# Transformer layer: layer norm, causal attention, routed expert feed-forward

A Trainium2 kernel in raw Bass, and a series of changes to it. Each change is traced through the code, then its result is given.

The kernel runs one layer on five engine programs ordered only by counting semaphores. After a layer norm, the loop over head pairs walks 20 groups per head: the tensor engine forms scores in `st`, the scalar engine exponentiates into `prob`, gpsimd or the vector engine computes the low part `p_lo`, and `p_times_v` follows `LAG` groups later. Background tasks (projections, row maxima and the shift for the next head, and the output projection of finished blocks) are placed by `background` in one list that all engines follow; they pass through the two `bg` banks, counted by `bg_ready` and `bg_drained`. Operands are split into high and low parts so that three matmuls approximate one full-precision product. A second layer norm, a router and nine expert passes then reuse the attention buffers.

## The inputs

The reference program's inputs, by name, type and shape:

~~~text
L0_attn_x: float32 [1, 2048, 128]
L0_attn_qkv_w: float32 [128, 16, 192]
L0_attn_qkv_b: float32 [16, 192]
L0_attn_out_w: float32 [16, 64, 128]
L0_attn_out_b: float32 [128]
L0_ffn_gate_w: float32 [8, 128]
L0_ffn_expert_gate: float32 [8, 352, 128]
L0_ffn_expert_up: float32 [8, 352, 128]
L0_ffn_expert_down: float32 [8, 128, 352]
L0_ffn_shared_gate: float32 [352, 128]
L0_ffn_shared_up: float32 [352, 128]
L0_ffn_shared_down: float32 [128, 352]
~~~

## The kernel

This version passes the check below. Parts that the changes do not touch are left out, as marked.

~~~python
from contextlib import ExitStack
import concourse.bass as bass
from concourse import mybir
F32, F32R = mybir.dt.float32, mybir.dt.float32r
F16, BF16, U32 = mybir.dt.float16, mybir.dt.bfloat16, mybir.dt.uint32
ALU, ACT = mybir.AluOpType, mybir.ActivationFunctionType
AX_X = mybir.AxisListType.X
P = 128
T = 2048
BLK = 512
NB = T // BLK
NT = T // P
H, D = 16, 64
PAIRS = H // 2
VW = 2 * D + 1
GROUPS = [(b, p) for b in range(NB) for p in range(2 * (b + 1))]
NG = len(GROUPS)
PRING, STRING, BGRING, QKRING = 5, 2, 2, 4
LAG = 3
EPS = 1e-5
NEG = -1.0e30
P_SCALE_LN = 2.772588722239781
F, FC = 352, 3
EXPERTS = 8
SHARED = EXPERTS
STEPS = NB * FC
HRING = 4
FLAG = 3
V_SLOTS = (5, 7, 9, 11)
MAX_FROM, MAX_TO, SHIFT_SLOT = 3, 18, 18
def ends_block(n):
    b, p = GROUPS[n]
    return p == 2 * b + 1
def spread(units, tasks):
    if not units:
        return list(tasks)
    order, done = [], 0
    for k, unit in enumerate(units):
        order.append(unit)
        upto = -(-len(tasks) * (k + 1) // len(units))
        order += tasks[done:upto]
        done = upto
    return order
SUB_ON_DVE = (0, 2, 4, 7, 10, 13, 17)
def sub_on_pool(n):
    return n not in SUB_ON_DVE
def vector_room(n):
    room = 1.6 if ends_block(n) else 2.6
    room -= 0.0 if sub_on_pool((n - 1) % NG) else 0.9
    room -= 0.5 if ends_block((n - LAG - 1) % NG) else 0.0
    room -= 0.3 if n in V_SLOTS else 0.0
    room -= 0.6 if n <= 4 else 0.0
    return max(room, 0.1)
def background(s, first, last):
    slots = [[] for _ in range(NG)]
    if not (last and s == 1):
        for k in range(4):
            slots[k].append(("qk", k))
            slots[V_SLOTS[k]].append(("v", k))
        chunks = [("max", t, c) for t in range(NT) for c in range((t + 4) // 4)]
        share = [vector_room(n) for n in range(MAX_FROM, MAX_TO)]
        room, n = 0.0, MAX_FROM - 1
        for task in chunks:
            while room < 0.5:
                n += 1
                room += len(chunks) * share[n - MAX_FROM] / sum(share)
            slots[n].append(task)
            room -= 1.0
        slots[SHIFT_SLOT].append(("shift",))
    if s == 0 and not first:
        slots[4].append(("att_t", 3))
        slots[7].append(("att_y", 3))
    if s == 1:
        for b, n in ((0, 6), (1, 10), (2, 16)):
            slots[n].append(("att_t", b))
            slots[n + 3].append(("att_y", b))
    return slots
def count(slots):
    return sum(map(len, slots))
PROLOGUE = sum((s for s in background(1, False, False)), [])
PROLOGUE = [t for t in PROLOGUE if not t[0].startswith("att")]
N_FIRST = count(background(0, True, False)) + count(background(1, True, False))
N_LOOP = count(background(0, False, False)) + count(background(1, False, False))
N_LAST = count(background(0, False, True)) + count(background(1, False, True))
TAIL = [("att_t", 3), ("att_y", 3)]
BG_TOTAL = len(PROLOGUE) + N_FIRST + N_LOOP * (PAIRS - 2) + N_LAST + len(TAIL)
assert N_LOOP % BGRING == 0
def bg_base(i, first):
    return len(PROLOGUE) if first else (i - 1) * N_LOOP + (len(PROLOGUE) + N_FIRST)
def bg_bank(k_static):
    return k_static % BGRING
def wait(eng, sem, value):
    if not isinstance(value, int) or value > 0:
        eng.wait_ge(sem, value)
def layer_kernel(nc, x_t, qkv_w, qk_bias_in, v_bias, out_w, out_bias, gate_w_t, ffn_w, out_t):
    ctx = ExitStack()
    with ctx:
        def sb(name, shape, dtype):
            return ctx.enter_context(nc.sbuf_tensor(name, shape, dtype))
        def psum(name, shape, dtype):
            return ctx.enter_context(nc.psum_tensor(name, shape, dtype))
        def sem(name):
            return ctx.enter_context(nc.semaphore(name))
# ... lines 104 to 116 left out
        row_max = sb("row_max", [P, NT, NB], F32)
        neg_max = sb("neg_max", [P, NT], F32)
        shift_row = sb("shift_row", [NT, P], F32R)
        std = sb("std", [P, NT], F32)
        rstd = sb("rstd", [P, NT], F32)
        attn = sb("attn", [P, NT, 2 * D], F32)
        qk32 = sb("qk32", [P, QKRING, BLK], F32)
        pv32 = sb("pv32", [P, 4, VW], F32)
        pv_sum = sb("pv_sum", [P, 4, D], F32)
        att32 = sb("att32", [P, BLK], F32)
        rden = sb("rden", [P, 4, 1], F32)
        att_hi = sb("att_hi", [P, BLK], F32R)
        att_lo = sb("att_lo", [P, BLK], F32R)
# ... lines 130 to 154 left out
        wsum = sb("wsum", [P, NT, 1], F32)
        iota8 = sb("iota8", [P, 1, EXPERTS], F32)
        hot = sb("hot", [P, 2, NT, EXPERTS], F32)
        comb = sb("comb", [P, NT, EXPERTS], F32)
        xw32 = sb("xw32", [P, 2, BLK], F32)
        e_raw = [sb(f"e_raw{s}", [P, 3 * FC * P], F32) for s in range(2)]
        h_lo = sb("h_lo", [P, HRING, BLK], F32R)
        sq = prob[:, 0:2, :].rearrange("p a b -> p (a b)")
        pflat = prob[:, :, :].rearrange("p a b -> p (a b)")
        silu = [pflat[:, k * BLK:(k + 1) * BLK] for k in range(HRING)]
        h32 = [pflat[:, (HRING + k) * BLK:(HRING + k + 1) * BLK] for k in range(HRING)]
        e_hi, e_lo = k_hi_one, q_lo_shift
        h_hi = [t[:, 3 * FC * P:3 * FC * P + BLK] for t in e_hi + e_lo]
        xw_hi, xw_lo = q_hihi, k_lohi
        w_tok = attn[:, :, :].rearrange("p a b -> p (a b)")
        comb_t = w_tok[0:EXPERTS, :]
        comb_dram = nc.dram_tensor("comb_dram", [EXPERTS, T], F32, kind="Internal").ap()
        st = psum("st", [P, STRING, 2, BLK], F32)
        bg = psum("bg", [P, BGRING, BLK], F32)
# ... lines 174 to 202 left out
        e_landed = [sem(f"e_landed{s}") for s in range(2)]
        w_tok_landed, xw_ready, xw_hi_ready, xw_lo_ready = sem("w_tok_landed"), sem("xw_ready"), sem("xw_hi_ready"), sem("xw_lo_ready")
        e_hi_ready, e_lo_ready = sem("e_hi_ready"), sem("e_lo_ready")
        gu_ready, silu_done, h_ready = sem("gu_ready"), sem("silu_done"), sem("h_ready")
        h_hi_ready, h_lo_ready, down_done = sem("h_hi_ready"), sem("h_lo_ready"), sem("down_done")
        out_copied_act, out_copied_dve, out_stored = sem("out_copied_act"), sem("out_copied_dve"), sem("out_stored")
        N_CONST = 8
        pool_per_head = sum(sub_on_pool(n) for n in range(NG))
        dve_per_head = NG - pool_per_head
        def lo_sem(G_head, n):
            if sub_on_pool(n):
                return lo_pool, G_head * pool_per_head + sum(sub_on_pool(k) for k in range(n + 1))
            return lo_dve, G_head * dve_per_head + sum(not sub_on_pool(k) for k in range(n + 1))
        def columns(n):
            b, p = GROUPS[n]
            return (256 if p == 2 * b + 1 else 0), BLK
        def blk(b):
            return slice(b * BLK, (b + 1) * BLK)
        def tile(t):
            return slice(t * P, (t + 1) * P)
        def max_width(t, c):
            return min(BLK, P * (t + 1) - BLK * c)
        def v_quad(slot, q, lo, hi):
            return v_parts[slot][:, 4 * q:4 * q + 4, lo:hi]
        def pairs(eng, body):
            body(0, True, False)
            with eng.Fori(1, PAIRS - 1) as i:
                body(i, False, False)
            body(PAIRS - 1, False, True)
# ... lines 232 to 235 left out
                body(j * 2 + 2, 1, False, False)
            body(7, 0, False, False)
            body(8, 1, False, True)
        block = ctx.enter_context(nc.Block())
        @block.sync
        def _(sp):
            def head_weights(h, s):
                hs = bass.ds(h, 1)
                sp.dma_start(w_raw[s][:], qkv_w[:, hs, :].rearrange("e h d -> e (h d)")).then_inc(head_w_landed[s], 16)
                sp.dma_start(qk_bias[s][:], qk_bias_in[hs, :, :].rearrange("o p c -> (o p) c")).then_inc(head_w_landed[s], 16)
                sp.dma_start(vb[s][:], v_bias[hs, :].broadcast_to([P, D])).then_inc(head_w_landed[s], 16)
            for b in range(NB):
                sp.dma_start(res[:, blk(b)], x_t[:, blk(b)]).then_inc(x_landed[b], 16)
            head_weights(0, 0)
            sp.dma_start(obias[:], out_bias).then_inc(small_landed, 16)
            sp.dma_start(gate_w[:], gate_w_t).then_inc(small_landed, 16)
            def dup_and_shift(h, s, shift_count):
                for b in range(NB):
                    sp.wait_ge(qk_hi_ready, h * NB + b + 1)
                    sp.dma_start(q_hihi[s][D:P, blk(b)].bitcast(F32), q_hihi[s][0:D, blk(b)].bitcast(F32)
                                 ).then_inc(q_dup_landed[b], 16)
                sp.dma_start(k_hi_one[s][0:D, :].bitcast(F32), k_lohi[s][D:P, :].bitcast(F32)).then_inc(k_dup_landed, 16)
                sp.wait_ge(bg_drained, shift_count)
                sp.dma_start(q_lo_shift[s][D:D + 1, :].bitcast(F32),
                             shift_row[:, :].bitcast(F32)).then_inc(shift_landed, 16)
            head_weights(1, 1)
            dup_and_shift(0, 0, len(PROLOGUE))
            def body(i, first, last):
                base = bg_base(i, first)
                for s in range(2):
                    h = i * 2 + s
                    tasks = sum(background(s, first, last), [])
                    sp.wait_ge(st_ready, h * NG + 1)
                    if s == 0:
                        wait(sp, wo_lo_ready, i)
                        sp.dma_start(wo_raw[:], out_w[bass.ds(i * P, P), :]).then_inc(wo_landed, 16)
                    if not last:
                        head_weights(h + 2, s)
                    if not (last and s == 1):
                        dup_and_shift(h + 1, 1 - s, base + tasks.index(("shift",)) + 1)
                    base = base + len(tasks)
            pairs(sp, body)
            def expert_weights(p, s, expert):
                sp.dma_start(e_raw[s][:], ffn_w[bass.ds(expert, 1), :, :].rearrange("o p w -> (o p) w")
                             ).then_inc(e_landed[s], 16)
            expert_weights(0, 1, SHARED)
            expert_weights(1, 0, 0)
            sp.wait_ge(comb_t_copied, 4)
            sp.dma_start(comb_dram, comb_t).then_inc(comb_stored, 16)
            sp.wait_ge(comb_stored, 16)
            def body(p, s, first, last):
                if last:
                    return
                if not first:
                    sp.wait_ge(xw_ready, p * NB)
                sp.dma_start(w_tok[:], comb_dram[bass.ds(p, 1), :].broadcast_to([P, T])
                             ).then_inc(w_tok_landed, 16)
                if isinstance(p, int) and p >= 7:
                    return
                sp.wait_ge(e_hi_ready, p + 1)
                sp.wait_ge(e_lo_ready, p + 1)
                expert_weights(p + 2, s, p + 1)
            passes(sp, body)
            for b in range(NB):
                done = (out_copied_act, out_copied_dve)[b % 2]
                sp.wait_ge(done, b // 2 + 1)
                sp.dma_start(out_t[:, blk(b)], xn[:, blk(b)]).then_inc(out_stored, 16)
            sp.wait_ge(out_stored, 16 * NB)
        @block.gpsimd
        def _(pool):
            nc.gpsimd.memset(ones_mean[:], 1.0 / P).then_inc(ones_ready, 1)
            nc.gpsimd.memset(ident[:], 0.0).then_inc(pool_self, 1)
            pool.wait_ge(pool_self, 1)
            nc.gpsimd.affine_select(out=ident[:], in_=ident[:], compare_op=ALU.not_equal, fill=1.0, base=0,
                                    pattern=[[-1, P]], channel_multiplier=1).then_inc(ones_ready, 1)
            nc.gpsimd.memset(eps[:], EPS).then_inc(eps_ready, 1)
            nc.gpsimd.memset(p_bias[:], P_SCALE_LN).then_inc(consts, 1)
            nc.gpsimd.memset(ident_bf[:], 0.0).then_inc(pool_self, 1)
            nc.gpsimd.memset(mask_rows[:], 0.0).then_inc(pool_self, 1)
            nc.gpsimd.memset(mask_cols[:], 0.0).then_inc(pool_self, 1)
            pool.wait_ge(pool_self, 4)
            nc.gpsimd.affine_select(out=ident_bf[:], in_=ident_bf[:], compare_op=ALU.not_equal, fill=1.0, base=0,
                                    pattern=[[-1, P]], channel_multiplier=1).then_inc(consts, 1)
            nc.gpsimd.affine_select(out=mask_rows[:], in_=mask_rows[:], compare_op=ALU.is_ge, fill=NEG, base=0,
                                    pattern=[[-1, P]], channel_multiplier=1).then_inc(consts, 1)
            nc.gpsimd.affine_select(out=mask_cols[:], in_=mask_cols[:], compare_op=ALU.is_ge, fill=NEG, base=0,
                                    pattern=[[1, P]], channel_multiplier=-1).then_inc(consts, 1)
            for s in range(2):
                nc.gpsimd.memset(v_parts[s][:, :, D:D + 1], 1.0).then_inc(consts, 1)
            nc.gpsimd.memset(row_max[:], -3.0e38).then_inc(consts, 1)
            nc.gpsimd.iota(iota8[:, 0, :], pattern=[[1, EXPERTS]], base=0, channel_multiplier=0,
                           allow_small_or_imprecise_dtypes=True).then_inc(consts, 1)
            pool.wait_ge(small_landed, 32)
            pool.wait_ge(ln_centered, NB)
            nc.gpsimd.tensor_scalar(res[:], res[:], obias[:, 0:1], None, ALU.add).then_inc(res_ready, 1)
            def v_low(h, s, q):
                pool.wait_ge(v_hi_ready, h * 4 + q + 1)
                nc.gpsimd.tensor_tensor(v_quad(s, q, D + 1, VW), v32[:, q % 2], v_quad(s, q, 0, D),
                                        ALU.subtract).then_inc(v_lo_ready, 1)
            def background_task(task, k, h, s, pair):
                if task[0] == "qk":
                    b = task[1]
                    pool.wait_ge(qk_hi_ready, h * NB + b + 1)
                    nc.gpsimd.tensor_tensor(q_lo_shift[s][0:D, blk(b)], qk32[0:D, b % QKRING], q_hihi[s][0:D, blk(b)],
                                            ALU.subtract).then_inc(q_lo_ready, 1)
                elif task[0] == "v":
                    v_low(h, s, task[1])
                elif task[0] == "att_t":
                    pool.wait_ge(att_hi_ready, pair * NB + task[1] + 1)
                    nc.gpsimd.tensor_tensor(att_lo[:], att32[:], att_hi[:], ALU.subtract).then_inc(att_lo_ready, 1)
            for task in PROLOGUE:
                background_task(task, None, 0, 0, None)
            def p_low(h, n):
                G = h * NG + n
# ... lines 350 to 354 left out
                o = p_lo[:, ring].rearrange("p (k c) -> p k c", k=2)[:, :, lo:hi]
                nc.gpsimd.tensor_tensor(o, a, b, ALU.subtract).then_inc(lo_pool, 1)
            def normalise(h, s, n):
                b = GROUPS[n][0]
                B = h * NB + b
# ... lines 360 to 365 left out
            def body(i, first, last):
                for s in range(2):
                    h = i * 2 + s
                    slots = background(s, first, last)
                    for n in range(NG):
                        m = (n - LAG - 1) % NG
                        if ends_block(m) and not (first and s == 0 and m > n):
                            normalise(h if m < n else h - 1, s if m < n else 1 - s, m)
                        for task in slots[n]:
                            if task[0] == "v":
                                background_task(task, None, h + 1, 1 - s, i if s else i - 1)
                        if sub_on_pool(n):
                            p_low(h, n)
                        for task in slots[n - 1] if n else []:
                            if task[0] in ("att_t", "qk"):
                                background_task(task, None, h + 1, 1 - s, i if s else i - 1)
# ... lines 382 to 385 left out
        def _(act):
# ... lines 387 to 390 left out
            def layer_norm(turn):
                for b in range(NB):
                    act.wait_ge(ln_centered, turn * NB + b + 1)
                    nc.scalar.activation(sq[:, blk(b)], xn[:, blk(b)], ACT.Square).then_inc(ln_sq, 1)
                    if b:
                        deviation(turn, b - 1)
                deviation(turn, NB - 1)
                for b in range(NB):
                    act.wait_ge(xn_ready, turn * NB + b + 1)
                    nc.scalar.copy(xn_hi[:, blk(b)], xn[:, blk(b)]).then_inc(xn_hi_ready, 1)
            def split_head_weights(h, s, landed):
                act.wait_ge(head_w_landed[s], landed)
                nc.scalar.copy(w_hi[s][:], w_raw[s][:, 0:2 * D]).then_inc(w_hi_ready, 1)
            def background_task(task, k, bank, h, s):
                if task[0] == "qk":
                    b = task[1]
                    act.wait_ge(bg_drained, k + 1)
                    nc.scalar.copy(q_hihi[s][0:D, blk(b)], qk32[0:D, b % QKRING])
                    nc.scalar.copy(k_lohi[s][D:P, blk(b)], qk32[D:P, b % QKRING]).then_inc(qk_hi_ready, 1)
                elif task[0] == "v":
                    q = task[1]
                    act.wait_ge(bg_drained, k + 1)
                    nc.scalar.copy(v_quad(s, q, 0, D), v32[:, q % 2]).then_inc(v_hi_ready, 1)
                elif task[0] == "att_t":
                    act.wait_ge(bg_drained, k + 1)
                    nc.scalar.copy(att_hi[:], att32[:]).then_inc(att_hi_ready, 1)
            def exps(h, n):
                G = h * NG + n
                lo, hi = columns(n)
                act.wait_ge(st_ready, G + 1)
                wait(act, p_used, G - PRING + 1)
                src = st[:, n % STRING, :, lo:hi]
                o32 = prob[:, n % PRING].rearrange("p (k c) -> p k c", k=2)[:, :, lo:hi]
# ... lines 424 to 428 left out
            layer_norm(0)
            act.wait_ge(consts, N_CONST)
            for k, task in enumerate(PROLOGUE):
                background_task(task, k, bg_bank(k), 0, 0)
            split_head_weights(1, 1, 48)
            def body(i, first, last):
                base, at = bg_base(i, first), bg_base(0 if first else 1, first)
                late = None
                for s in range(2):
                    h = i * 2 + s
                    slots = background(s, first, last)
                    for n in range(NG):
                        exps(h, n)
                        for task in slots[n]:
                            if task[0] == "att_t":
                                late = (task, base, bg_bank(at), h + 1, 1 - s)
                            else:
                                background_task(task, base, bg_bank(at), h + 1, 1 - s)
                            base, at = base + 1, at + 1
                        if late and not any(t[0] == "att_t" for t in slots[n]):
                            background_task(*late)
                            late = None
                        if n == 10 and not last:
                            split_head_weights(h + 2, s, (i + 2) * 48)
                        if n == 10 and s == 0:
                            act.wait_ge(wo_landed, i * 16 + 16)
                            wait(act, bg_drained, base)
                            nc.scalar.copy(wo_hi[:], wo_raw[:]).then_inc(wo_hi_ready, 1)
            pairs(act, body)
            k = BG_TOTAL - 2
# ... lines 459 to 462 left out
            for b in range(NB):
                act.wait_ge(comb_t_ready, 1)
                nc.scalar.copy(comb_t[:, blk(b)], mean_bank[b][0:EXPERTS, :]).then_inc(comb_t_copied, 1)
            def expert_hi(p, s, landed):
                act.wait_ge(e_landed[s], landed)
                nc.scalar.copy(e_hi[s][:, 0:3 * FC * P], e_raw[s][:]).then_inc(e_hi_ready, 1)
            def hidden_hi(Q, q):
                act.wait_ge(h_ready, Q + 1)
                wait(act, down_done, Q - HRING + 1)
                nc.scalar.copy(h_hi[q % HRING], h32[q % HRING]).then_inc(h_hi_ready, 1)
            expert_hi(0, 1, 16)
            def body(p, s, first, last):
                for q in range(STEPS):
                    Q = p * STEPS + q
                    act.wait_ge(gu_ready, Q + 1)
                    nc.scalar.activation(silu[q % HRING], st[:, q % 2, 0, :], ACT.Silu).then_inc(silu_done, 1)
                    if not (first and q == 0):
                        hidden_hi(Q - 1, (q - 1) % STEPS)
                    if last:
                        continue
                    if q == 2:
                        wait(act, down_done, p * STEPS)
                        expert_hi(p + 1, 1 - s, e_count(p, s))
                    if 3 <= q < 3 + NB:
                        b = q - 3
                        act.wait_ge(xw_ready, p * NB + b + 1)
                        nc.scalar.copy(xw_hi[1 - s][:, blk(b)], xw32[:, b % 2]).then_inc(xw_hi_ready, 1)
            def e_count(p, s):
                return (p + 1) * 8 + 16 if s == 0 else (p + 2) * 8
            passes(act, body)
            hidden_hi(9 * STEPS - 1, STEPS - 1)
            for b in (0, 2):
                act.wait_ge(down_done, 8 * STEPS + FC * (b + 1))
                nc.scalar.copy(xn[:, blk(b)], y_bank[b]).then_inc(out_copied_act, 1)
        @block.vector
        def _(dve):
            def normal(turn, b):
                dve.wait_ge(ln_spread, turn * NB + b + 1)
                nc.vector.tensor_tensor(xn[:, blk(b)], xn[:, blk(b)], mean_bank[b], ALU.mult).then_inc(xn_ready, 1)
                if b:
                    low_part(turn, b - 1)
# ... lines 504 to 507 left out
            def layer_norm(turn):
                for b in range(NB):
                    if turn == 0:
                        dve.wait_ge(x_landed[b], 16)
                    dve.wait_ge(ln_mean, turn * NB + b + 1)
                    nc.vector.tensor_tensor(xn[:, blk(b)], res[:, blk(b)], mean_bank[b], ALU.subtract
                                            ).then_inc(ln_centered, 1)
                for b in range(NB):
                    dve.wait_ge(ln_std, turn * NB + b + 1)
                    nc.vector.reciprocal(rstd[:, 4 * b:4 * b + 4], std[:, 4 * b:4 * b + 4]).then_inc(ln_rstd, 1)
                    if b:
                        normal(turn, b - 1)
                normal(turn, NB - 1)
                low_part(turn, NB - 1)
            def split_head_weights(h, s):
                dve.wait_ge(w_hi_ready, h + 1)
                nc.vector.tensor_tensor(w_lo[s][:], w_raw[s][:, 0:2 * D], w_hi[s][:], ALU.subtract
                                        ).then_inc(w_lo_ready, 1)
            def background_task(task, k, bank, h, s, maxes, att):
                dve.wait_ge(bg_ready, k + 1)
                if task[0] == "qk":
                    b = task[1]
                    wait(dve, q_lo_ready, h * NB + b - QKRING + 1)
                    wait(dve, k_lo_ready, h * NB + b - QKRING + 1)
                    nc.vector.tensor_scalar(qk32[:, b % QKRING], bg[:, bank], qk_bias[s][:, 0:1], None, ALU.add
                                            ).then_inc(bg_drained, 1)
                elif task[0] == "v":
                    q = task[1]
                    wait(dve, v_lo_ready, h * 4 + q - 1)
                    nc.vector.tensor_tensor(v32[:, q % 2], bg[:, bank].rearrange("p (r c) -> p r c", r=4)[:, :, D:P],
                                            vb[s][:].unsqueeze(1).broadcast_to([P, 4, D]), ALU.add
                                            ).then_inc(bg_drained, 1)
                elif task[0] == "max":
                    t, c = task[1:]
                    nc.vector.tensor_reduce(row_max[:, t, c:c + 1], bg[:, bank, 0:max_width(t, c)], AX_X,
                                            ALU.max).then_inc(bg_drained, 1)
                    if (t, c) == (NT - 1, NB - 1):
                        dve.wait_ge(bg_drained, k + 1)
                        nc.vector.tensor_reduce(neg_max[:], row_max[:], AX_X, ALU.max, negate=True
                                                ).then_inc(neg_max_ready, 1)
                elif task[0] == "shift":
                    wait(dve, shift_landed, h * 16)
                    nc.vector.tensor_copy(shift_row[:], bg[0:NT, bank, 0:P]).then_inc(bg_drained, 1)
                elif task[0] == "att_t":
                    wait(dve, att_lo_ready, att * NB + task[1])
                    nc.vector.tensor_copy(att32[:], bg[:, bank]).then_inc(bg_drained, 1)
                elif task[0] == "att_y":
                    b = task[1]
                    nc.vector.tensor_tensor(res[:, blk(b)], res[:, blk(b)], bg[:, bank], ALU.add
                                            ).then_inc(bg_drained, 1)
            def p_low(h, n, k):
                lo, hi = columns(n)
                if k == 0:
                    dve.wait_ge(exp_done, h * NG + n + 1)
                cols = slice(k * BLK + lo, k * BLK + hi)
                ring = n % PRING
                low = nc.vector.tensor_tensor(p_lo[:, ring, cols], prob[:, ring, cols], p_hi[:, ring, cols],
                                              ALU.subtract)
                if k == 1:
                    low.then_inc(lo_dve, 1)
            def key_low(h, s, b):
                dve.wait_ge(qk_hi_ready, h * NB + b + 1)
                nc.vector.tensor_tensor(k_lohi[s][0:D, blk(b)], qk32[D:P, b % QKRING], k_lohi[s][D:P, blk(b)],
                                        ALU.subtract).then_inc(k_lo_ready, 1)
            def evacuate(h, n, s):
                b = GROUPS[n][0]
                B = h * NB + b
                wait(dve, attn_ready, B)
                dve.wait_ge(p_used, h * NG + n + 1)
                nc.vector.tensor_copy(pv32[:].rearrange("p (a j) c -> p a j c", a=2), pv4).then_inc(pv_drained, 1)
                dve.wait_ge(pv_drained, B + 1)
                nc.vector.reciprocal(rden[:], pv32[:, :, D:D + 1]).then_inc(rden_ready, 1)
            nc.vector.memset(k_hi_one[0][D:D + 1, :].bitcast(F32), 1.0).then_inc(one_rows, 1)
            layer_norm(0)
            split_head_weights(0, 0)
            dve.wait_ge(consts, N_CONST)
            for k, task in enumerate(PROLOGUE):
                background_task(task, k, bg_bank(k), 0, 0, None, None)
                if k and PROLOGUE[k - 1][0] == "qk":
                    key_low(0, 0, PROLOGUE[k - 1][1])
            nc.vector.memset(k_hi_one[1][D:D + 1, :].bitcast(F32), 1.0).then_inc(one_rows, 1)
            split_head_weights(1, 1)
            dve.wait_ge(res_ready, 1)
            def body(i, first, last):
                base, at = bg_base(i, first), bg_base(0 if first else 1, first)
                for s in range(2):
                    h = i * 2 + s
                    slots = background(s, first, last)
                    for n in range(NG):
                        m = (n - LAG - 1) % NG
                        if ends_block(m) and not (first and s == 0 and m > n):
                            evacuate(h if m < n else h - 1, m, s if m < n else 1 - s)
                        m = (n - 1) % NG
                        units = []
                        if not sub_on_pool(m) and not (first and s == 0 and n == 0):
                            units = [(p_low, h if n else h - 1, m, k) for k in range(2)]
                        for item in spread(units, slots[n]):
                            if callable(item[0]):
                                item[0](*item[1:])
                                continue
                            background_task(item, base, bg_bank(at), h + 1, 1 - s, None, i if s else i - 1)
                            base, at = base + 1, at + 1
                        for task in slots[n - 1] if n else []:
                            if task[0] == "qk":
                                key_low(h + 1, 1 - s, task[1])
                        if n == 10 and not last:
                            split_head_weights(h + 2, s)
                        if n == 10 and s == 0:
                            dve.wait_ge(wo_hi_ready, i + 1)
                            nc.vector.tensor_tensor(wo_lo[:], wo_raw[:], wo_hi[:], ALU.subtract
                                                    ).then_inc(wo_lo_ready, 1)
# ... lines 619 to 626 left out
            def own(ins):
                steps[0] += 1
                ins.then_inc(router, 1)
                dve.wait_ge(router, steps[0])
            dve.wait_ge(logits_ready, 1)
            logits = st[:, 0, 0, 0:NT * EXPERTS].rearrange("p (t e) -> p t e", e=EXPERTS)
            nc.vector.tensor_reduce(lg_max[:, :, 0], logits, AX_X, ALU.max).then_inc(router_max, 1)
            dve.wait_ge(router_max, 1)
            own(nc.vector.tensor_tensor(lg[:], logits, lg_max[:].broadcast_to([P, NT, EXPERTS]), ALU.subtract))
# ... lines 636 to 650 left out
            for r in range(2):
                own(nc.vector.tensor_tensor(hot[:, r], iota8[:].broadcast_to([P, NT, EXPERTS]),
                                            top_atf[:, :, r:r + 1].broadcast_to([P, NT, EXPERTS]), ALU.is_equal))
                own(nc.vector.tensor_tensor(hot[:, r], hot[:, r],
                                            top_w[:, :, r:r + 1].broadcast_to([P, NT, EXPERTS]), ALU.mult))
            nc.vector.tensor_tensor(comb[:], hot[:, 0], hot[:, 1], ALU.add).then_inc(comb_ready, 1)
            def expert_lo(p, s):
                dve.wait_ge(e_hi_ready, p + 1)
                nc.vector.tensor_tensor(e_lo[s][:, 0:3 * FC * P], e_raw[s][:], e_hi[s][:, 0:3 * FC * P],
                                        ALU.subtract).then_inc(e_lo_ready, 1)
            def hidden_lo(Q, q):
                dve.wait_ge(h_hi_ready, Q + 1)
                nc.vector.tensor_tensor(h_lo[:, q % HRING], h32[q % HRING], h_hi[q % HRING],
                                        ALU.subtract).then_inc(h_lo_ready, 1)
            def weighted_input(p, b):
                if b == 0:
                    dve.wait_ge(w_tok_landed, p * 16 + 16)
                wait(dve, xw_lo_ready, p * NB + b - 1)
                nc.vector.tensor_tensor(xw32[:, b % 2], xn[:, blk(b)], w_tok[:, blk(b)], ALU.mult
                                        ).then_inc(xw_ready, 1)
# ... lines 671 to 675 left out
            def body(p, s, first, last):
                for q in range(STEPS):
                    Q = p * STEPS + q
                    dve.wait_ge(silu_done, Q + 1)
                    nc.vector.tensor_tensor(h32[q % HRING], silu[q % HRING], st[:, q % 2, 1, :], ALU.mult
                                            ).then_inc(h_ready, 1)
                    if not (first and q == 0):
                        hidden_lo(Q - 1, (q - 1) % STEPS)
                    if last:
                        continue
                    if q == 3:
                        expert_lo(p + 1, 1 - s)
                    if 4 <= q < 4 + NB:
                        weighted_lo(p, 1 - s, q - 4)
                    if 2 <= q < 2 + NB:
                        weighted_input(p, q - 2)
            passes(dve, body)
            hidden_lo(9 * STEPS - 1, STEPS - 1)
            for b in (1, 3):
                dve.wait_ge(down_done, 8 * STEPS + FC * (b + 1))
                nc.vector.tensor_copy(xn[:, blk(b)], y_bank[b]).then_inc(out_copied_dve, 1)
        @block.tensor
        def _(pe):
            def mm3(out, w_hi_ap, w_lo_ap, x_hi_ap, x_lo_ap, start, stop, skip=False):
                nc.tensor.matmul(out, w_hi_ap, x_hi_ap, start=start, stop=False, skip_group_check=skip)
                nc.tensor.matmul(out, w_hi_ap, x_lo_ap, start=False, stop=False, skip_group_check=skip)
                return nc.tensor.matmul(out, w_lo_ap, x_hi_ap, start=False, stop=stop, skip_group_check=skip)
            def layer_norm(turn):
                for b in range(NB):
                    if turn == 0:
                        pe.wait_ge(x_landed[b], 16)
                    nc.tensor.matmul(mean_bank[b], ones_mean[:], res[:, blk(b)], start=True, stop=True
                                     ).then_inc(ln_mean, 1)
                for b in range(NB):
                    pe.wait_ge(ln_sq, turn * NB + b + 1)
                    for t in range(4):
                        mm = nc.tensor.matmul(y_bank[b][:, t:t + 1], sq[:, tile(4 * b + t)], ones_mean[:, 0:1],
                                              start=True, stop=True)
                    mm.then_inc(ln_var, 1)
                for b in range(NB):
                    pe.wait_ge(ln_rstd, turn * NB + b + 1)
                    for t in range(4 * b, 4 * b + 4):
                        mm = nc.tensor.matmul(mean_bank[b][:, tile(t % 4)], rstd[:, t:t + 1].broadcast_to([P, P]),
                                              ident[:], start=True, stop=True)
                    mm.then_inc(ln_spread, 1)
            def background_task(task, k, bank, h, s, pair):
                wait(pe, bg_drained, k - BGRING + 1)
                if task[0] == "qk":
# ... lines 724 to 747 left out
                elif task[0] == "shift":
                    pe.wait_ge(neg_max_ready, h + 1)
                    nc.tensor.transpose(bg[0:NT, bank, 0:P], neg_max[:], ident[:]).then_inc(bg_ready, 1)
                elif task[0] == "att_t":
                    b = task[1]
# ... lines 753 to 756 left out
                elif task[0] == "att_y":
                    pe.wait_ge(wo_lo_ready, pair + 1)
                    pe.wait_ge(att_lo_ready, pair * NB + task[1] + 1)
                    mm3(bg[:, bank], wo_hi[:], wo_lo[:], att_hi[:], att_lo[:], True, True).then_inc(bg_ready, 1)
            def scores(h, s, n, k):
                G = h * NG + n
                b, p = GROUPS[n]
                lo, hi = columns(n)
                if k == 0:
                    wait(pe, exp_done, G - STRING + 1)
                if k == 0 and n == 0:
                    pe.wait_ge(shift_landed, h * 16 + 16)
                    pe.wait_ge(q_lo_ready, h * NB + NB)
                    pe.wait_ge(k_dup_landed, h * 16 + 16)
                kt = 2 * p + k
# ... lines 772 to 783 left out
            def p_times_v(h, s, n, k):
                b, p = GROUPS[n]
                if k == 0:
                    if n == 0:
                        pe.wait_ge(v_lo_ready, h * 4 + 4)
                    if p == 0:
                        wait(pe, pv_drained, h * NB + b)
                    pe.wait_ge(*lo_sem(h, n))
                kt = 2 * p + k
# ... lines 793 to 798 left out
                                          start=False, stop=(kt == 4 * b + j), skip_group_check=True)
                if k == 1:
                    mm.then_inc(p_used, 1)
            pe.wait_ge(ones_ready, 2)
            layer_norm(0)
            pe.wait_ge(xn_lo_ready, NB)
            pe.wait_ge(consts, N_CONST)
            for k, task in enumerate(PROLOGUE):
                background_task(task, k, bg_bank(k), 0, 0, None)
            def body(i, first, last):
                base, at = bg_base(i, first), bg_base(0 if first else 1, first)
                for s in range(2):
                    h = i * 2 + s
                    slots = background(s, first, last)
                    for n in range(NG):
                        m = (n - LAG) % NG
                        units = [(scores, h, s, n, 0), (scores, h, s, n, 1)]
                        if m < n:
                            units += [(p_times_v, h, s, m, 0), (p_times_v, h, s, m, 1)]
                        elif not (first and s == 0):
                            units += [(p_times_v, h - 1, 1 - s, m, 0), (p_times_v, h - 1, 1 - s, m, 1)]
                        for item in spread(units, slots[n]):
                            if callable(item[0]):
                                item[0](*item[1:])
                                continue
                            background_task(item, base, bg_bank(at), h + 1, 1 - s, i if s else i - 1)
                            base, at = base + 1, at + 1
            pe.wait_ge(one_rows, 2)
            pairs(pe, body)
            for n in range(NG - LAG, NG):
                for k in range(2):
                    p_times_v(H - 1, 1, n, k)
            for k, task in zip((BG_TOTAL - 2, BG_TOTAL - 1), TAIL):
                background_task(task, k, bg_bank(k), None, None, PAIRS - 1)
# ... lines 833 to 845 left out
            pe.wait_ge(xn_lo_ready, 2 * NB)
            pe.wait_ge(comb_t_copied, NB)
            def down(Q, s, q, final):
                b, c = divmod(q, FC)
                d = slice((2 * FC + c) * P, (2 * FC + c + 1) * P)
                pe.wait_ge(h_lo_ready, Q + 1)
                mm3(y_bank[b], e_hi[s][:, d], e_lo[s][:, d], h_hi[q % HRING], h_lo[:, q % HRING],
                    False, final and c == FC - 1, skip=True).then_inc(down_done, 1)
            def body(p, s, first, last):
                pe.wait_ge(e_lo_ready, p + 1)
                for q in range(STEPS):
                    Q = p * STEPS + q
                    b, c = divmod(q, FC)
                    wait(pe, h_ready, Q - 1)
                    g = slice(c * P, (c + 1) * P)
                    u = slice((FC + c) * P, (FC + c + 1) * P)
                    if not first and c == 0:
                        pe.wait_ge(xw_lo_ready, (p - 1) * NB + b + 1)
                    up_hi, up_lo = (xn_hi, xn_lo) if first else (xw_hi[s], xw_lo[s])
                    mm3(st[:, q % 2, 0, :], e_hi[s][:, g], e_lo[s][:, g], xn_hi[:, blk(b)], xn_lo[:, blk(b)],
                        True, True)
                    mm3(st[:, q % 2, 1, :], e_hi[s][:, u], e_lo[s][:, u], up_hi[:, blk(b)], up_lo[:, blk(b)],
                        True, True).then_inc(gu_ready, 1)
                    m = (q - FLAG) % STEPS
                    if m < q:
                        down(Q - FLAG, s, m, last)
                    elif not first:
                        down(Q - FLAG, 1 - s, m, False)
# ... lines 874 to 876 left out
def kernel(L0_attn_x, L0_attn_qkv_w, L0_attn_qkv_b, L0_attn_out_w, L0_attn_out_b, L0_ffn_gate_w,
# ... lines 878 to 882 left out
    def rows(*parts):
        return np.concatenate([np.asarray(p) for p in parts], axis=0)
# ... lines 885 to 907 left out
    args = [nc.dram_tensor(n, a.shape, mybir.dt.from_np(a.dtype), kind="ExternalInput").ap()
            for n, a in arrays.items()]
    args.append(nc.dram_tensor("out_t", (P, T), F32, kind="ExternalOutput").ap())
# ... lines 911 to 914 left out
~~~

## The check

Each version is built for the chip and then run in the instruction-level simulator with its race detector on. The run must end, and the outputs must be finite and agree with the reference within bounds. A version can fail by a data race (a PSUM bank conflict among them), a semaphore race, a deadlock, NaN or inf, wrong values, a read of memory that it has not written, or a refusal by the build. The simulator fills memory that was never written with NaN and refuses most reads of bytes that still belong to an earlier tile.

## Change 1, to the kernel above

~~~diff
--- before.py
+++ after.py
@@ -15,7 +15,7 @@
 VW = 2 * D + 1
 GROUPS = [(b, p) for b in range(NB) for p in range(2 * (b + 1))]
 NG = len(GROUPS)
-PRING, STRING, BGRING, QKRING = 5, 2, 2, 4
+PRING, STRING, BGRING = 4, 2, 2
 LAG = 3
 EPS = 1e-5
 NEG = -1.0e30
@@ -44,13 +44,6 @@
 SUB_ON_DVE = (0, 2, 4, 7, 10, 13, 17)
 def sub_on_pool(n):
     return n not in SUB_ON_DVE
-def vector_room(n):
-    room = 1.6 if ends_block(n) else 2.6
-    room -= 0.0 if sub_on_pool((n - 1) % NG) else 0.9
-    room -= 0.5 if ends_block((n - LAG - 1) % NG) else 0.0
-    room -= 0.3 if n in V_SLOTS else 0.0
-    room -= 0.6 if n <= 4 else 0.0
-    return max(room, 0.1)
 def background(s, first, last):
     slots = [[] for _ in range(NG)]
     if not (last and s == 1):
@@ -58,7 +51,7 @@
             slots[k].append(("qk", k))
             slots[V_SLOTS[k]].append(("v", k))
         chunks = [("max", t, c) for t in range(NT) for c in range((t + 4) // 4)]
-        share = [vector_room(n) for n in range(MAX_FROM, MAX_TO)]
+        share = [0.6 if ends_block(n) else 1.0 for n in range(MAX_FROM, MAX_TO)]
         room, n = 0.0, MAX_FROM - 1
         for task in chunks:
             while room < 0.5:
@@ -120,7 +113,7 @@
         std = sb("std", [P, NT], F32)
         rstd = sb("rstd", [P, NT], F32)
         attn = sb("attn", [P, NT, 2 * D], F32)
-        qk32 = sb("qk32", [P, QKRING, BLK], F32)
+        qk32 = sb("qk32", [P, 2, BLK], F32)
         pv32 = sb("pv32", [P, 4, VW], F32)
         pv_sum = sb("pv_sum", [P, 4, D], F32)
         att32 = sb("att32", [P, BLK], F32)
@@ -158,13 +151,13 @@
         comb = sb("comb", [P, NT, EXPERTS], F32)
         xw32 = sb("xw32", [P, 2, BLK], F32)
         e_raw = [sb(f"e_raw{s}", [P, 3 * FC * P], F32) for s in range(2)]
+        h_hi = sb("h_hi", [P, HRING, BLK], F32R)
         h_lo = sb("h_lo", [P, HRING, BLK], F32R)
         sq = prob[:, 0:2, :].rearrange("p a b -> p (a b)")
         pflat = prob[:, :, :].rearrange("p a b -> p (a b)")
         silu = [pflat[:, k * BLK:(k + 1) * BLK] for k in range(HRING)]
         h32 = [pflat[:, (HRING + k) * BLK:(HRING + k + 1) * BLK] for k in range(HRING)]
         e_hi, e_lo = k_hi_one, q_lo_shift
-        h_hi = [t[:, 3 * FC * P:3 * FC * P + BLK] for t in e_hi + e_lo]
         xw_hi, xw_lo = q_hihi, k_lohi
         w_tok = attn[:, :, :].rearrange("p a b -> p (a b)")
         comb_t = w_tok[0:EXPERTS, :]
@@ -336,7 +329,7 @@
                 if task[0] == "qk":
                     b = task[1]
                     pool.wait_ge(qk_hi_ready, h * NB + b + 1)
-                    nc.gpsimd.tensor_tensor(q_lo_shift[s][0:D, blk(b)], qk32[0:D, b % QKRING], q_hihi[s][0:D, blk(b)],
+                    nc.gpsimd.tensor_tensor(q_lo_shift[s][0:D, blk(b)], qk32[0:D, b % 2], q_hihi[s][0:D, blk(b)],
                                             ALU.subtract).then_inc(q_lo_ready, 1)
                 elif task[0] == "v":
                     v_low(h, s, task[1])
@@ -405,8 +398,8 @@
                 if task[0] == "qk":
                     b = task[1]
                     act.wait_ge(bg_drained, k + 1)
-                    nc.scalar.copy(q_hihi[s][0:D, blk(b)], qk32[0:D, b % QKRING])
-                    nc.scalar.copy(k_lohi[s][D:P, blk(b)], qk32[D:P, b % QKRING]).then_inc(qk_hi_ready, 1)
+                    nc.scalar.copy(q_hihi[s][0:D, blk(b)], qk32[0:D, b % 2])
+                    nc.scalar.copy(k_lohi[s][D:P, blk(b)], qk32[D:P, b % 2]).then_inc(qk_hi_ready, 1)
                 elif task[0] == "v":
                     q = task[1]
                     act.wait_ge(bg_drained, k + 1)
@@ -469,7 +462,7 @@
             def hidden_hi(Q, q):
                 act.wait_ge(h_ready, Q + 1)
                 wait(act, down_done, Q - HRING + 1)
-                nc.scalar.copy(h_hi[q % HRING], h32[q % HRING]).then_inc(h_hi_ready, 1)
+                nc.scalar.copy(h_hi[:, q % HRING], h32[q % HRING]).then_inc(h_hi_ready, 1)
             expert_hi(0, 1, 16)
             def body(p, s, first, last):
                 for q in range(STEPS):
@@ -527,9 +520,9 @@
                 dve.wait_ge(bg_ready, k + 1)
                 if task[0] == "qk":
                     b = task[1]
-                    wait(dve, q_lo_ready, h * NB + b - QKRING + 1)
-                    wait(dve, k_lo_ready, h * NB + b - QKRING + 1)
-                    nc.vector.tensor_scalar(qk32[:, b % QKRING], bg[:, bank], qk_bias[s][:, 0:1], None, ALU.add
+                    wait(dve, q_lo_ready, h * NB + b - 1)
+                    wait(dve, k_lo_ready, h * NB + b - 1)
+                    nc.vector.tensor_scalar(qk32[:, b % 2], bg[:, bank], qk_bias[s][:, 0:1], None, ALU.add
                                             ).then_inc(bg_drained, 1)
                 elif task[0] == "v":
                     q = task[1]
@@ -567,7 +560,7 @@
                     low.then_inc(lo_dve, 1)
             def key_low(h, s, b):
                 dve.wait_ge(qk_hi_ready, h * NB + b + 1)
-                nc.vector.tensor_tensor(k_lohi[s][0:D, blk(b)], qk32[D:P, b % QKRING], k_lohi[s][D:P, blk(b)],
+                nc.vector.tensor_tensor(k_lohi[s][0:D, blk(b)], qk32[D:P, b % 2], k_lohi[s][D:P, blk(b)],
                                         ALU.subtract).then_inc(k_lo_ready, 1)
             def evacuate(h, n, s):
                 b = GROUPS[n][0]
@@ -660,7 +653,7 @@
                                         ALU.subtract).then_inc(e_lo_ready, 1)
             def hidden_lo(Q, q):
                 dve.wait_ge(h_hi_ready, Q + 1)
-                nc.vector.tensor_tensor(h_lo[:, q % HRING], h32[q % HRING], h_hi[q % HRING],
+                nc.vector.tensor_tensor(h_lo[:, q % HRING], h32[q % HRING], h_hi[:, q % HRING],
                                         ALU.subtract).then_inc(h_lo_ready, 1)
             def weighted_input(p, b):
                 if b == 0:
@@ -849,7 +842,7 @@
                 b, c = divmod(q, FC)
                 d = slice((2 * FC + c) * P, (2 * FC + c + 1) * P)
                 pe.wait_ge(h_lo_ready, Q + 1)
-                mm3(y_bank[b], e_hi[s][:, d], e_lo[s][:, d], h_hi[q % HRING], h_lo[:, q % HRING],
+                mm3(y_bank[b], e_hi[s][:, d], e_lo[s][:, d], h_hi[:, q % HRING], h_lo[:, q % HRING],
                     False, final and c == FC - 1, skip=True).then_inc(down_done, 1)
             def body(p, s, first, last):
                 pe.wait_ge(e_lo_ready, p + 1)
~~~

The change sets `PRING` to 4, drops `QKRING` so that `qk32` has two slots, replaces `vector_room` by simpler weights for the `max` tasks, and gives `h_hi` a buffer of its own. Two things are to be checked: whether each `qk32` slot is rewritten only after its `q_lo_ready` and `k_lo_ready` readers finish, and whether four `prob` slots suffice for `LAG` and the `silu` and `h32` views.

The `qk` task of block `b` writes `qk32[:, b % 2]`, last used by block number `h * NB + b - 2`. Its readers are the scalar copies, gpsimd's subtraction, which waits for `qk_hi_ready`, and `key_low`. `wait(dve, q_lo_ready, h * NB + b - 1)` and its `k_lo_ready` twin ask for exactly that block's increments, so every reader has finished. Both are reachable: in group n - 1 the vector engine issues `key_low` of n - 2, and gpsimd its subtraction, before `qk` n waits.

`sq` fits T columns into two `prob` slots, so a slot has 1024 and four have 4096: exactly the eight 512-column views of `silu` and `h32`. NG = 20 is a multiple of 4, so `n % PRING` rotates evenly across heads. `exps` of group G waits for `p_used` at G - 3, which `p_times_v` of G - 4 supplies in tensor group G - 1, before the scores of G. Four slots suffice. The separate `h_hi` slot is rewritten only once `down_done` reaches Q - 3, its last reader's count.

Verdict: it passes the check.

Result: the version passed the check.

## Change 2, on top of change 1

~~~diff
--- before.py
+++ after.py
@@ -795,7 +795,6 @@
             pe.wait_ge(ones_ready, 2)
             layer_norm(0)
             pe.wait_ge(xn_lo_ready, NB)
-            pe.wait_ge(consts, N_CONST)
             for k, task in enumerate(PROLOGUE):
                 background_task(task, k, bg_bank(k), 0, 0, None)
             def body(i, first, last):
@@ -816,7 +815,6 @@
                                 continue
                             background_task(item, base, bg_bank(at), h + 1, 1 - s, i if s else i - 1)
                             base, at = base + 1, at + 1
-            pe.wait_ge(one_rows, 2)
             pairs(pe, body)
             for n in range(NG - LAG, NG):
                 for k in range(2):
~~~

The change removes the tensor engine's waits on `consts`, before the prologue, and on `one_rows`, before `pairs`. Two things are to be checked: whether row `D` of both `k_hi_one` buffers is ordered before the `scores` matmuls that read it by the remaining waits, and whether the constants counted by `consts` are ordered before every tensor-engine read of them by the remaining waits.

Row `D` of `k_hi_one[0]` is set by the first vector instruction, that of `k_hi_one[1]` by a memset right after the vector prologue. `scores` of head h, group 0, waits for `shift_landed` at `h * 16 + 16`, and that DMA follows `sp.wait_ge(bg_drained, shift_count)`. For head 0 the count is the prologue's 49 vector drains; for head 1 it ends at the first body's `shift` task. Each is issued after the memset of its row, and the Trainium skill, "PSUM — Partial Sum Buffer", calls the VectorE queue strict FIFO. Both rows precede their reads.

The vector engine still runs `dve.wait_ge(consts, N_CONST)` before it drains prologue task 0. Tensor task k runs `wait(pe, bg_drained, k - BGRING + 1)`, so from k = 2 it needs one drain and, through it, all 8 increments. Tasks 0 and 1 are `("qk", 0)` and `("qk", 1)`, projections to which only `qk_bias` is added; nothing printed gives them a mask, identity or value column. `layer_norm` reads `ident`, covered by `ones_ready`. The counted constants stay ordered.

Verdict: it passes the check.

Result: the version passed the check.

## Change 3, to the kernel above

~~~diff
--- before.py
+++ after.py
@@ -41,7 +41,7 @@
         order += tasks[done:upto]
         done = upto
     return order
-SUB_ON_DVE = (0, 2, 4, 7, 10, 13, 17)
+SUB_ON_DVE = (0, 2, 5, 8, 10, 13, 17)
 def sub_on_pool(n):
     return n not in SUB_ON_DVE
 def vector_room(n):
~~~

The change moves the `p_low` subtraction of groups 4 and 7 from the vector engine to gpsimd, and that of groups 5 and 8 the other way. Two things are to be checked: whether `lo_sem` gives `p_times_v` the semaphore and count that the producing engine reaches for each group, and whether gpsimd's order of `v_low`, `p_low` and the `qk` subtraction leaves no cycle of waits.

`lo_sem` counts the groups of one kind up to n, and the new set still has 7 vector and 13 gpsimd groups. Group 5 is the third vector group, `lo_dve` at 7h + 3, and group 8 the fourth. Group 4 is gpsimd's third, `lo_pool` at 13h + 3, and group 7 its fifth. The vector loop takes `m = (n - 1) % NG` and increments at `k == 1`; gpsimd runs `p_low(h, n)` in group n. Both ascend and visit each group once, so producers and counts agree.

In group 4 gpsimd runs `p_low` of 4 and then the `qk` 3 subtraction, which `scores` needs only in the next head. In group 7 it runs `v_low` of q = 1 and then `p_low` of 7. That `v_low` needs the other engines' group 7, where the tensor engine waits for `p_low` of 4, issued three groups before; none waits for `p_low` of 7, which is read in tensor group 10. Groups 5 and 8, subtracted in vector groups 6 and 9, are read in 8 and 11. Every such wait points backwards, and `vector_room` only shares the 40 `max` tasks differently over groups 3 to 17 of the one list, so no cycle closes.

Verdict: it passes the check.

Result: the version passed the check.

## Change 4, to the kernel above

~~~diff
--- before.py
+++ after.py
@@ -26,7 +26,7 @@
 STEPS = NB * FC
 HRING = 4
 FLAG = 3
-V_SLOTS = (5, 7, 9, 11)
+V_SLOTS = (5, 8, 10, 12)
 MAX_FROM, MAX_TO, SHIFT_SLOT = 3, 18, 18
 def ends_block(n):
     b, p = GROUPS[n]
~~~

The change moves the last three `v` background tasks of each head from groups 7, 9 and 11 to groups 8, 10 and 12. Two things are to be checked: whether each `v32` slot is rewritten only after its copy and `v_low` have read it, and whether the engines agree on task order and `bg_drained` counts in group 10, where `v` now meets an `att_t` task.

The `v` task q writes `v32[:, q % 2]` after `wait(dve, v_lo_ready, h * 4 + q - 1)`, the count that includes `v_low` of q - 2. That `v_low` itself waits for `v_hi_ready` at `h * 4 + q + 1` of its own q, so the scalar copy has finished too. With the new places, q = 2 in group 10 needs the `v_low` of group 5, and q = 3 in group 12 that of group 8. Both lie groups earlier on gpsimd, so each slot is free and each wait is reachable.

For s == 1, `slots[10]` holds `("v", 2)` first, any `max` tasks next and `("att_t", 1)` last, because `background` appends them so; every engine walks that list. The scalar engine copies `v` in group 10, stores `att_t` in `late` with its own `base`, and runs it in group 11, whose slot has no `att_t`. gpsimd runs `v_low` in group 10 and takes `att_t` from `slots[n - 1]` in group 11. The vector `att_t` waits for the `att_lo_ready` that gpsimd gave in group 7. Task totals are unchanged, and through `vector_room` the `max` tasks only shift among groups 3 to 17 of the one list, so order and counts agree.

Verdict: it passes the check.

Result: the version passed the check.

## Change 5, on top of change 4

~~~diff
--- before.py
+++ after.py
@@ -26,7 +26,7 @@
 STEPS = NB * FC
 HRING = 4
 FLAG = 3
-V_SLOTS = (5, 8, 10, 12)
+V_SLOTS = (8, 12, 18, 19)
 MAX_FROM, MAX_TO, SHIFT_SLOT = 3, 18, 18
 def ends_block(n):
     b, p = GROUPS[n]
~~~

The change moves the four `v` background tasks of each head from groups 5, 8, 10 and 12 to groups 8, 12, 18 and 19. Two things are to be checked: whether `v_low` and `p_low` in gpsimd's groups 18 and 19 leave no cycle of waits, and whether each `v` task's read of `vb` is ordered before the `head_weights` DMA that reloads that buffer.

Groups 18 and 19 are gpsimd groups, and there `v_low` of q = 2 and 3 precedes `p_low`. These need the other engines' `v` work of the same group, which waits back on `v_low` of q = 0 and 1 in groups 8 and 12. `p_low` of 18 and 19 is first read in tensor groups 1 and 2 of the next head. No cycle closes.

In the first body's s = 0 half the list has 49 tasks after the prologue's 49. `("shift",)` in group 18 has index 47 and `("v", 3)` in group 19 index 48. The sync engine waits for `bg_drained` at 49 + 47 + 1 = 97; the drain of `v` 3, which reads `vb[1]`, is the 98th. For s = 1 it waits for `st_ready` at 21 and issues `head_weights(3, 1)`, which rewrites `vb[1]`. On the tensor engine, `scores` of head 1 waits for `exp_done`, `shift_landed`, `q_lo_ready` and `k_dup_landed`, and the `qk` task beside it for `bg_drained` at 97. None asks for the 98th drain, so the DMA races with the vector engine's read of `vb[1]`.

Verdict: it fails with a data race.

Result: the version failed with a data race.

~~~text
RaceCondition: Single-core race (core 0)
WRITE(vb1) without proper synchronization with prior op READ(vb1) which is DVE instruction #150, but this WRITE is only synchronized with DVE instructions through #149. The current op is SDMA packets on HWDGE queue of SP (qSPDynamicHW) engines 0,1,2,3,4,5,6,7,8,9,10,11,12,13,14,15 (#30 on engine 0).
Prior Instruction I-2456 : DVE TensorTensor wait:S[v_lo_ready]>=6 out=[dt.float32@v32_set+256:[[512, 128], [1, 256]]] in=[dt.float32@bg_set+576:[[1024, 128], [128, 4], [1, 64]], dt.float32@vb1_set:[[64, 128], [0, 4], [1, 64]]] op=AluOpType.add  update:S[bg_drained]++1
[cut]
~~~

## Change 6, on top of change 1

~~~diff
--- before.py
+++ after.py
@@ -199,7 +199,7 @@
         gu_ready, silu_done, h_ready = sem("gu_ready"), sem("silu_done"), sem("h_ready")
         h_hi_ready, h_lo_ready, down_done = sem("h_hi_ready"), sem("h_lo_ready"), sem("down_done")
         out_copied_act, out_copied_dve, out_stored = sem("out_copied_act"), sem("out_copied_dve"), sem("out_stored")
-        N_CONST = 8
+        N_CONST = 10
         pool_per_head = sum(sub_on_pool(n) for n in range(NG))
         dve_per_head = NG - pool_per_head
         def lo_sem(G_head, n):
@@ -232,6 +232,10 @@
         block = ctx.enter_context(nc.Block())
         @block.sync
         def _(sp):
+            for b in range(NB):
+                sp.dma_start(res[:, blk(b)], x_t[:, blk(b)]).then_inc(x_landed[b], 16)
+            sp.dma_start(obias[:], out_bias).then_inc(small_landed, 16)
+            sp.dma_start(gate_w[:], gate_w_t).then_inc(small_landed, 16)
             def head_weights(h, s):
                 hs = bass.ds(h, 1)
                 sp.dma_start(w_raw[s][:], qkv_w[:, hs, :].rearrange("e h d -> e (h d)")).then_inc(head_w_landed[s], 16)
~~~

The change raises `N_CONST` from 8 to 10 and issues the loads of `res`, `obias` and `gate_w` an extra time at the start of the sync queue. Two things are to be checked: whether the waits on `x_landed` and `small_landed` cover every DMA that writes the buffers then read, and whether the increments of `consts` reach the value that three engines wait for.

The sync queue now issues every `res` block twice, each time with `.then_inc(x_landed[b], 16)`, so `x_landed[b]` ends at 32 and `small_landed` at 64, while readers wait for 16 and 32. Between the two loads of `res[:, blk(0)]` stand five other DMAs and no wait, and both write the same bytes. The Trainium skill, "DMA: Bandwidth & Descriptors", says one queue and engine do not order two DMAs' writes; only a wait on the completion semaphore does. The second write of `res` therefore races with the first. The readers do not cover it either: a second load that lands late would also undo gpsimd's in-place addition of `obias` to `res`.

`consts` still receives 8 increments: four for `p_bias`, `ident_bf` and the masks, two for `v_parts`, one each for `row_max` and `iota8`. Three engines wait for 10, so a deadlock is a second fault. They reach that wait only after `layer_norm(0)`, which needs `x_landed`, whereas the repeated load stands among the first DMAs. The data race is met first.

Verdict: it fails with a data race.

Result: the version failed with a data race.

~~~text
RaceCondition: Single-core race (core 0)
WRITE(res) without proper synchronization with prior op WRITE(res) that updates x_landed0 to 16, but this WRITE only waited on x_landed0 >= 0. Both are SDMA packets (numbered per (queue, engine) ring, over the whole run, in the order their producers registered them): prior is packets on HWDGE queue of SP (qSPDynamicHW) engines 0,1,2,3,4,5,6,7,8,9,10,11,12,13,14,15 (#0 on engine 0); current is packets on HWDGE queue of SP (qSPDynamicHW) engines 0,1,2,3,4,5,6,7,8,9,10,11,12,13,14,15 (#6 on engine 0): same ring (engine 0), but no packet from #0 up to (not including) #6 carries DMB or WB, and a bi [cut]
[cut]
~~~

## Change 7, on top of change 1

~~~diff
--- before.py
+++ after.py
@@ -570,7 +570,6 @@
                 nc.vector.tensor_copy(pv32[:].rearrange("p (a j) c -> p a j c", a=2), pv4).then_inc(pv_drained, 1)
                 dve.wait_ge(pv_drained, B + 1)
                 nc.vector.reciprocal(rden[:], pv32[:, :, D:D + 1]).then_inc(rden_ready, 1)
-            nc.vector.memset(k_hi_one[0][D:D + 1, :].bitcast(F32), 1.0).then_inc(one_rows, 1)
             layer_norm(0)
             split_head_weights(0, 0)
             dve.wait_ge(consts, N_CONST)
~~~

The change removes the vector-engine memset that writes 1.0 to row `D` of `k_hi_one[0]` and increments `one_rows`. Two things are to be checked: whether row `D` of `k_hi_one[0]` is written before the `scores` matmuls of an even head read it, and whether `one_rows` reaches the value 2 that the tensor engine waits for before `pairs`.

Row `D` of `k_hi_one[0]` had one printed writer before the head loop, the deleted memset. The sync engine's `k_dup_landed` DMA fills only `k_hi_one[s][0:D, :]`, so nothing writes that row before `scores` of head 0. An even head would read memory never written, but that read lies behind the next wait.

`one_rows` keeps a single increment, the memset of `k_hi_one[1]` after the vector prologue, so it stops at 1. The tensor engine finishes its 49 prologue tasks and parks on `pe.wait_ge(one_rows, 2)` in front of `pairs(pe, body)`. No `scores` runs and `st_ready` stays 0. The scalar engine parks in `exps` on `st_ready` at 1, and the sync engine on the same value at the start of its body. The vector engine's first body task waits for `bg_ready` at 50, which only the tensor engine gives. gpsimd's first `p_low` needs exponentials that the scalar engine cannot produce. No parked engine has an increment of `one_rows` left to run, so the kernel deadlocks before the unwritten row is read.

Verdict: it deadlocks.

Result: the version deadlocked.

~~~text
DeadlockException: Deadlock detected!
simulate(): machine quiescent with 29 timeline(s) still parked — deadlock:
  core 0 I-2299: parked on SemWait { wait: SyncWait { sync_type: semaphore, id: 137, ant_name: Some("bg_ready"), wait_mode: sem_ge_imm, wait_value: Some(50), wait_reg: None }, receive_overhead_ns: 11 }
  core 0 I-346: parked on SemWait { wait: SyncWait { sync_type: semaphore, id: 129, ant_name: Some("exp_done"), wait_mode: sem_ge_imm, wait_value: Some(2), wait_reg: None }, receive_overhead_ns: 35 }
  core 0 I-348: parked on DeviceAcquire { device: Engine { engine: Pool, component: WAIT_STAGE }, role: OTHER, parts: DeviceParts { mask: 65535, mode: 0 } }
  core 0 I-350: parked on DeviceAcquire { device: Engine { engine: Pool, component: WAIT_STAGE }, role: OTHER, parts: DeviceParts { mask: 65535, mode: 0 } }
[cut]
~~~
